# A change to a kernel

A Trainium2 kernel in raw Bass. Each change is traced through the code before it is run; then its result is given, and at the end why.

## The inputs

From the reference program:

~~~python
kernel_name = 'mk_vit_tower_postln_d1_tok_img768_r4_a96de0'
~~~

The reference program's inputs, by name, type and shape:

~~~text
x: float32 [64, 3, 518, 518]
L0_tok_cls_token: float32 [1, 1, 192]
L0_tok_W: float32 [192, 6912]
L0_tok_b: float32 [192]
L0_attn_U_Q: float32 [96, 192]
L0_attn_V_Q: float32 [192, 96]
L0_attn_U_K: float32 [96, 192]
L0_attn_V_K: float32 [192, 96]
L0_attn_U_V: float32 [96, 192]
L0_attn_V_V: float32 [192, 96]
L0_attn_bias_q: float32 [192]
L0_attn_bias_k: float32 [192]
L0_attn_bias_v: float32 [192]
L0_attn_M_U: float32 [16, 64]
L0_attn_M_V: float32 [64, 16]
L0_ffn_Wr: float32 [192, 8]
L0_ffn_br: float32 [8]
L0_ffn_Wfc: float32 [8, 192, 768]
L0_ffn_bfc: float32 [8, 768]
L0_ffn_Wproj: float32 [8, 768, 192]
L0_ffn_bproj: float32 [8, 192]
~~~

## The kernel

This version passes the check below. Parts that the changes do not touch are left out, as marked.

~~~python
from contextlib import ExitStack
import numpy as np
import concourse.bass as bass
from concourse import mybir
F32 = mybir.dt.float32
I32 = mybir.dt.int32
ALU = mybir.AluOpType
ACT = mybir.ActivationFunctionType
AXX = mybir.AxisListType.X
P = 128
N = 518
HALF = N // 2
# ... lines 13 to 16 left out
NL = 6
LEFT = [0, 129, 130, HALF, 388, 389]
FOLD = np.arange(1, P + 1)
FOLDED = [FOLD, HALF - FOLD, HALF + FOLD, N - FOLD]
B, C, E = 64, 3, 192
IMAGES = B * C
STAGE = 48
BINS, BINSZ = 16, 2304
JC = BINSZ // P
JP = JC // 2
DOUBLES = V * V * 2
MIXED = 4
PAIRS = BINS // 2
PAIR_ORDER = [PAIRS - 1] + list(range(PAIRS - 1))
LOW, MID, TOP = 42, 70, KEEP + 1
# ... lines 32 to 35 left out
EH = E // 2
S = BINS + 1
T = S * B
HEADS, HD, RANK, RM = 12, 16, 96, 64
HH = HEADS // 2
EXPERTS, FF = 8, 768
FC = FF // P
TILES = -(-T // P)
EPS = 1e-5
def parity_trig(pos):
    a = 2 * np.pi / N * np.asarray(pos, np.float64)[:, None]
    fe, fo = 2 * np.arange(NE), 2 * np.arange(NE) + 1
    t = np.stack([np.cos(a * fe), np.cos(a * fo), np.sin(a * fe), np.sin(a * fo)], 1)
# ... lines 49 to 65 left out
        for after in MIXED_AFTER:
# ... lines 67 to 119 left out
def dft_phase(nc, d, scratch, weight, rows, ident, spare, last_mags):
# ... lines 121 to 132 left out
    LOW = P // XB
    MH = P // 2
    assert STAGES % 2 == 0 and PARTS < STEPS - 1 and NU * PARTS == V
    with ExitStack() as ctx:
        sb = lambda n, s: ctx.enter_context(nc.sbuf_tensor(n, s, F32))
        ps = lambda n: ctx.enter_context(nc.psum_tensor(n, [P, 512], F32))
        sem = lambda n: ctx.enter_context(nc.semaphore(n))
# ... lines 140 to 164 left out
        full_in, tables_in = sem("full_in"), sem("tables_in")
# ... lines 166 to 182 left out
        rooted = sem("rooted")
# ... lines 184 to 188 left out
        def _(sp):
# ... lines 190 to 195 left out
            def load_low(n, i):
                rows = bass.ds(n, 1) if not isinstance(n, int) else slice(n, n + 1)
# ... lines 198 to 209 left out
            for m in range(XB):
                at = m * LOW
                sp.dma_start(low[at + NL:at + 2 * NL, 0, :], d["left"]).then_inc(tables_in, 16)
                sp.dma_start(low[at:at + NL, 1, :], d["left"]).then_inc(tables_in, 16)
# ... lines 214 to 237 left out
            for s in range(STAGES):
# ... lines 239 to 260 left out
                if s:
                    sp.wait_ge(rooted, s * STAGE)
# ... lines 263 to 271 left out
        def _(pe):
# ... lines 273 to 308 left out
            def leftovers(base, peeled):
# ... lines 310 to 313 left out
                for t in range(2):
                    for slot in range(XB):
                        rows = slice(slot * LOW, slot * LOW + 2 * NL)
# ... lines 317 to 341 left out
            pe.wait_ge(tables_in, 16 * 2 * XB)
# ... lines 343 to 347 left out
        def _(dve):
# ... lines 349 to 358 left out
            def fold_columns(n, j, peeled):
# ... lines 360 to 365 left out
                for k, op in ((0, ALU.add), (1, ALU.subtract)):
                    ins = nc.vector.tensor_tensor(
                        fold_x[:, i, 2 * k:2 * k + 2].rearrange("p a u -> p (a u)"), a, b, op)
                ins.then_inc(folded_x, 1)
            def combine(n, j, peeled):
# ... lines 371 to 376 left out
                nc.vector.tensor_tensor(parts[:, i, 1], a, b, ALU.add).then_inc(parts_done, 1)
# ... lines 378 to 387 left out
            for m in range(LB):
# ... lines 389 to 392 left out
                for side, lines in enumerate((pre_c[:, m], pre_r[:, m])):
                    nc.vector.tensor_tensor(pre_f[:, i, side, 0:2], lines[:, 0:2], lines[:, 2:4], ALU.add)
                    ins = nc.vector.tensor_tensor(pre_f[:, i, side, 2:4], lines[:, 0:2], lines[:, 2:4],
                                                  ALU.subtract)
                ins.then_inc(pre_folded, 1)
# ... lines 398 to 407 left out
        def _(act):
# ... lines 409 to 415 left out
            def copy_high(n, j, peeled):
# ... lines 417 to 420 left out
                nc.scalar.copy(high[:, i], rows_ps[i][1][:, 0:2 * U]).then_inc(high_copied, 1)
# ... lines 422 to 429 left out
            def square(n, j, peeled):
                i = j % 2
                act.wait_ge(parts_done, n + 1)
                if not peeled:
                    act.wait_ge(added, n - 1)
                nc.scalar.activation(squares[:, i].rearrange("p w u -> p (w u)"),
                                     parts[:, i].rearrange("p w u -> p (w u)"), ACT.Square)\
                    .then_inc(squared, 1)
            def root(n, j, half, at):
                one = slice(at, at + 1) if isinstance(at, int) else bass.ds(at, 1)
                dst = mags[half][0:V, :, :, one].rearrange("p u s a -> p s (u a)")
                nc.scalar.activation(dst, power2[:, j % 2].rearrange("p (s u) -> p s u", s=2), ACT.Sqrt)\
                    .then_inc(rooted, 1)
# ... lines 443 to 469 left out
        def _(pool):
            def add(n, j, peeled):
                i = j % 2
                pool.wait_ge(squared, n + 1)
                if not peeled:
                    pool.wait_ge(rooted, n - 1)
                ins = nc.gpsimd.tensor_tensor(power2[:, i].rearrange("p (w v) -> p w v", w=2),
                                              squares[:, i, :, 0:V], squares[:, i, ::-1, V:U], ALU.add)
                ins.then_inc(added, 1)
# ... lines 479 to 483 left out
GB = 16
NBG = B // GB
GROUPS = 2 * NBG
HS = HH * S
GC = GB * S
QP = 32
QI = P // QP
# ... lines 491 to 493 left out
RB = 4
def head_masks():
    f, r = np.arange(EH) // HD, np.arange(HS) // S
    of_head = (f[:, None] == np.arange(HH)).astype(np.float32)
# ... lines 498 to 504 stand in the diff
        gathered = sb("gathered", [P, JP, 2, 2 * IMAGES])
        by_sign = sb("by_sign", [P, RB, 2, 2 * IMAGES])
        code = sb("code", [EH, 2, S])
        tok_bias = sb("tok_bias", [EH, 2])
        cls = sb("cls", [EH, 2])
        offset = sb("offset", [EH, 2, S])
        pair_rows = sb("pair_rows", [P, E])
        tokens = sb("tokens", [EH, 2, S, B])
        down = sb("down", [EH, 3, 2, RANK])
        up = sb("up", [RANK, 3, E])
        bias = sb("bias", [EH, 3, 2])
# ... lines 516 to 524 left out
        qm = sb("qm", [EH, 2, B * S + QP])
        k = sb("k", [EH, 2, B, S])
        k_rows = sb("k_heads", [P, 2 * GB * HS])
        k_heads = k_rows[0:EH].rearrange("p (g b h s) -> p g b h s", g=2, b=GB, h=HH)
        fix = k_rows[:, 0:2 * MIXED * 2 * IMAGES].rearrange("p (f n w) -> p f n w", f=MIXED, n=2)
        shared = last_mags.rearrange("p u s i -> p (u s i)")
        low_heads = shared[0:RANK, 0:2 * GB * HS].rearrange("p (g b h s) -> p g b h s", g=2, b=GB, h=HH)
        v_heads = shared[0:HS, 2 * GB * HS:2 * GB * (HS + 2 * EH)]\
            .rearrange("p (g b h f) -> p g b h f", g=2, b=GB, h=2)
        top = sb("top", [P, GROUPS, GB // QI, HH])
        total = sb("total", [P, GROUPS, GB // QI, HH])
        probs = sb("head_probs", [P, 2, GB // QI, HH, S])
# ... lines 537 to 556 stand in the diff
        mixed_in = [sem(f"mixed_in{f}") for f in range(MIXED)]
        mixed_out = [sem(f"mixed_out{f}") for f in range(MIXED)]
        tile_end, first_use = radial_rows()[1:]
        _, block_end, mixed_base, _ = power_layout()
        loads = [(code, "code"), (tok_bias, "tok_b"), (cls, "cls"), (down, "down"), (up, "up"),
                 (bias, "bias"), (m_u, "m_u"), (m_v, "m_v"), (of_head, "of_head"),
# ... lines 563 to 568 left out
        images = lambda bg: slice(bg * GB, (bg + 1) * GB)
        of = lambda bg: slice(bg * GC, (bg + 1) * GC)
# ... lines 571 to 578 left out
        def _(sp):
            for n, (vs, us) in enumerate(FLUSH_BLOCKS):
                power = power_block(scratch["power"], n)[IMAGES // STAGE - 1]
                sp.dma_start(power[0].rearrange("v u s i -> v u (s i)"),
                             last_mags[vs, us].rearrange("v u s i -> v u (s i)")).then_inc(block_out[n], 16)
                for sign in range(2):
                    sp.dma_start(power[1, :, :, sign], last_mags[vs, us, 1 - sign]).then_inc(block_out[n], 16)
# ... lines 586 to 590 left out
            for name, dst in tables.items():
                sp.dma_start(dst[:], d[name]).then_inc(tables_in, 16)
            sp.wait_ge(tables_in, 16 * len(tables))
        @block.gpsimd
        def _(pool):
# ... lines 596 to 603 left out
            def gather(dst, column, signal, end):
                nc.gpsimd.indirect_dma_start(
                    dst, None, scratch["power"][0:end],
                    bass.IndirectOffsetOnAxis(ap=rows[:, column:column + 1], axis=0)).then_inc(signal, 16)
# ... lines 608 to 622 left out
        def _(pe):
# ... lines 624 to 671 left out
            def pair(p, first):
                acc = bank[6 * (p % 2)][:, 0:E]
# ... lines 674 to 695 left out
            def values(v):
                bg = v // 2
                pe.wait_ge(low_spread, bg + 1)
                for i in range(v % 2 * (GB // 2), (v % 2 + 1) * (GB // 2)):
                    n = bg * (GB // 2) + i // 2
                    if i % 2 == 0 and n >= 3:
                        pe.wait_ge(v_copied, n - 2)
# ... lines 703 to 719 left out
            def turned(g):
                pe.wait_ge(weights_done, g + 1)
                if g:
                    pe.wait_ge(probs_copied, g)
# ... lines 724 to 727 left out
                mm.then_inc(turned_mm, 1)
            def weighted(g):
                bg, h = divmod(g, 2)
                pe.wait_ge(v_copied, (bg + 1) * (GB // 2))
                pe.wait_ge(probs_copied, g + 1)
                if g:
                    pe.wait_ge(out_copied, g)
                for i in range(GB):
                    at_q, at_f = i % QI * QP, i // QI * EH
                    mm = nc.tensor.matmul(bank[5][at_q:at_q + QP, at_f:at_f + EH],
                                          probs_t[:, g % 2, i // QI, i % QI], v_heads[:, bg % 2, i, h],
                                          start=True, stop=True)
                mm.then_inc(weighted_mm, 1)
            def back(g):
                pe.wait_ge(out_copied, g + 1)
                if g:
                    pe.wait_ge(residual_done, g)
                for c in range(GB // QI):
# ... lines 746 to 781 stand in the diff
                    weighted(g - 1)
                if g + 1 < GROUPS:
                    values(g + 1)
                if g < GROUPS:
# ... lines 786 to 809 stand in the diff
                if n >= RB:
                    act.wait_ge(chunk_used, n - RB + 1)
                src = gathered[:, j].rearrange("p n (g s i) -> p s n g i", s=2, i=STAGE)
                for k in range(2):
                    ins = nc.scalar.copy(by_sign[:, n % RB, k].rearrange("p (n g i) -> p n g i", n=2, i=STAGE),
                                         src[:, k])
                ins.then_inc(parted, 1)
            def copy_rows(c):
# ... lines 818 to 820 left out
                nc.scalar.copy(pair_rows[:], bank[6 * ((c - 1) % 2)][:, 0:E]).then_inc(pair_copied, 1)
# ... lines 822 to 841 left out
            def spread_low(bg):
                if bg >= 2:
                    act.wait_ge(v_mm, (bg - 1) * (GB // 2))
                src = low_v[:, :, images(bg)].rearrange("p (o s) b -> p b o s", o=1)
                nc.scalar.copy(low_heads[:, bg % 2], src.to_broadcast([RANK, GB, HH, S]))\
                    .then_inc(low_spread, 1)
            def exp(g):
                act.wait_ge(shifted, g + 1)
                x = probs[:, g % 2].rearrange("p c h s -> p (c h s)")
                nc.scalar.activation(x, x, ACT.Exp).then_inc(exp_done, 1)
            def copy_out(g):
                act.wait_ge(weighted_mm, g + 1)
# ... lines 854 to 859 stand in the diff
            for g in range(GROUPS):
                if g + 1 < GROUPS:
# ... lines 862 to 867 stand in the diff
                nc.scalar.copy(probs_t[:, g % 2].rearrange("p c a q -> p (c a q)"), bank[3][0:HS, :])\
# ... lines 869 to 885 stand in the diff
            V_.memset(ones[:], 1.0 / E).then_inc(ones_set, 1)
            V_.memset(h1[:, :, T:], 0.0).then_inc(pad_set, 1)
            V_.memset(qm[:, :, B * S:], 0.0).then_inc(pad_set, 1)
            by_position = lambda a: a.rearrange("p (b s) -> p s b", s=S)
            dve.wait_ge(weights_in, 16 * len(loads))
            for h in range(2):
                V_.tensor_scalar(offset[:, h, 1:S], code[:, h, 1:S], tok_bias[:, h:h + 1], None, ALU.add)
                ins = V_.tensor_scalar(offset[:, h, 0:1], code[:, h, 0:1], cls[:, h:h + 1], None, ALU.add)
            ins.then_inc(offset_done, 1)
            dve.wait_ge(mixer_mm, 1)
            V_.scalar_tensor_tensor(out=mixer[:], in0=bank[5][0:EH, 0:EH], scalar=float(HD) ** -0.5,
                                    in1=feat_feat[:], op0=ALU.mult, op1=ALU.mult).then_inc(mixer_done, 1)
            dve.wait_ge(offset_done, 1)
            V_.tensor_copy(tokens[:, :, 0, :], offset[:, :, 0:1].to_broadcast([EH, 2, B])).then_inc(tokens_done, 1)
            for c in range(PAIRS + 1):
                n = width(c)
                if c:
                    dve.wait_ge(turn_mm, c)
                    for h in range(2):
                        o = offset[:, h, at(c)].rearrange("p (s o) -> p s o", o=1).to_broadcast([EH, 2, B])
                        ins = V_.tensor_tensor(tokens[:, h, at(c)], wide(bank[1][0:EH, h * P:(h + 1) * P]), o,
                                               ALU.add)
                    ins.then_inc(tokens_done, 1)
# ... lines 909 to 913 left out
                for h in range(2):
                    V_.tensor_scalar(q[:, h, 0:n], bank[3][0:EH, h * P:h * P + n], bias[:, 0, h:h + 1], None,
                                     ALU.add)
                    ins = V_.tensor_scalar(k[:, h].rearrange("p b s -> p s b")[:, at(c)],
                                           wide(bank[3][0:EH, (2 + h) * P:(2 + h) * P + n]),
                                           bias[:, 1, h:h + 1], None, ALU.add)
                ins.then_inc(up_copied, 1)
                dve.wait_ge(qm_mm, c + 1)
                for h in range(2):
                    ins = V_.tensor_copy(by_position(qm[:, h, 0:B * S])[:, at(c)],
                                         wide(bank[4][0:EH, h * P:h * P + n]))
                ins.then_inc(qm_copied, 1)
# ... lines 926 to 935 left out
            def less_top(g):
# ... lines 937 to 940 left out
                if g >= 2:
                    dve.wait_ge(turned_mm, g - 1)
                V_.tensor_tensor(probs[:, g % 2], x, along(top[:, g]), ALU.subtract).then_inc(shifted, 1)
            def weights(g):
                dve.wait_ge(exp_done, g + 1)
                V_.tensor_reduce(total[:, g], probs[:, g % 2], AXX, ALU.add).then_inc(summed, 1)
                dve.wait_ge(summed, g + 1)
                V_.reciprocal(total[:, g], total[:, g]).then_inc(inverted, 1)
                dve.wait_ge(inverted, g + 1)
                V_.tensor_tensor(probs[:, g % 2], probs[:, g % 2], along(total[:, g]), ALU.mult)\
                    .then_inc(weights_done, 1)
            def value_rows(v):
                bg = v // 2
                for i in range(v % 2 * (GB // 4), (v % 2 + 1) * (GB // 4)):
                    n = bg * (GB // 2) + i
                    dve.wait_ge(v_mm, n + 1)
                    if i == 0 and bg >= 2:
                        dve.wait_ge(weighted_mm, 2 * bg - 2)
                    mask = row_feat[:].rearrange("p (o f) -> p o f", o=1).to_broadcast([HS, 4, EH])
                    V_.tensor_tensor(v_heads[:, bg % 2, 2 * i:2 * i + 2].rearrange("p b h f -> p (b h) f"),
                                     value_bank[n % 3][0:HS, 0:2 * E].rearrange("p (a f) -> p a f", a=4),
                                     mask, ALU.mult).then_inc(v_copied, 1)
            def residual(g):
# ... lines 964 to 1007 stand in the diff
                if g + 2 < GROUPS:
# ... lines 1009 to 1022 stand in the diff
REST = E - P
PICKS = 2 * TILES
LOT = 6
def routing_tables():
    before = np.triu(np.ones((P, P), np.float32), 1)
    count = np.arange(EXPERTS, dtype=np.float32)
    rows = {
        "counts": np.broadcast_to(count, (TILES, EXPERTS)),
        "limits": np.broadcast_to(P * np.arange(TILES, dtype=np.float32), (EXPERTS, TILES)),
        "upto": np.tril(np.ones((EXPERTS, EXPERTS), np.float32)),
# ... lines 1033 to 1050 left out
def expert_tables():
    return {
        "w_router": [EH, 2, EXPERTS], "before": [P, P], "b_proj": [EXPERTS, E],
        "b_router": [P, TILES, EXPERTS],
        "counts": [P, TILES, EXPERTS],
        "limits": [P, EXPERTS, TILES],
        "upto": [P, EXPERTS, EXPERTS],
        "tile_no": [P, NT, EXPERTS],
        "valid": [P, TILES, EXPERTS],
# ... lines 1060 to 1066 stand in the diff
    full = T // P
    pieces = [(t, min(t + TG, full), P) for t in range(0, full, TG)] + [(full, TILES, T - full * P)]
    assert TILES == full + 1 and full % TG
    RT = [P, TILES, EXPERTS]
    with ExitStack() as ctx:
        sb = lambda n, s, t=F32: ctx.enter_context(nc.sbuf_tensor(n, s, t))
        sem = lambda n: ctx.enter_context(nc.semaphore(n))
        all_ones = sb("all_ones", [P, P])
# ... lines 1075 to 1081 stand in the diff
        ahead = sb("ahead", [P, TILES + 1, EXPERTS])
        need = sb("need", [P, EXPERTS, TILES])
        tri = sb("tri", [P, EXPERTS, EXPERTS])
# ... lines 1085 to 1101 left out
        w_proj = sb("w_proj", [P, XT, FC, E])
        b_fc = sb("b_fc", [P, XT, FC])
        slot_rows = sb("slot_rows", [P, XT, 2 * P])
        moments = sb("moments", [P, TILES, 6])
        mean_var = sb("mean_var", [P, TILES, 2])
        features = sb("features", [P, 2, 2, P])
        hidden = sb("hidden", [P, 2, FC, P])
# ... lines 1109 to 1119 stand in the diff
        x_in = [sem(f"e_x_in{i}") for i in range(XT)]
        y_out = [sem(f"e_y_out{i}") for i in range(XT)]
        y_in = [sem(f"e_y_in{i}") for i in range(TILES // TG)]
        block = ctx.enter_context(nc.Block())
        @block.sync
        def _(sp):
            def load(j, i):
                at = bass.ds(j, 1) if not isinstance(j, int) else slice(j, j + 1)
                e = sp.value_load(owner[0:1, at], min_val=0, max_val=EXPERTS - 1)
                one = bass.ds(e, 1)
                sp.dma_start(w_fc[:, i], d["w_fc"][one].rearrange("a p c f -> (a p) c f")).then_inc(w_in[i], 16)
# ... lines 1131 to 1140 stand in the diff
            with sp.Fori(0, NT // XT - 1) as k:
                for i in range(XT):
                    j = sp.snap(k * XT + i)
# ... lines 1144 to 1149 left out
            for t0, t1, r in pieces:
                src = scratch["results"][2 * t0 * P:2 * (t0 * P + (t1 - t0) * r)]
                sp.dma_start(results[0:r, t0:t1].rearrange("p t k e -> p t (k e)"),
                             src.rearrange("(t p k) e -> p t (k e)", p=r, k=2)).then_inc(y_in[t0 // TG], 16)
            rows_out = out.rearrange("b s e -> (b s) e")
            for t0, t1, r in pieces:
                sp.wait_ge(out_ready, t0 // TG + 1)
                sp.dma_start(rows_out[t0 * P:t0 * P + (t1 - t0) * r].rearrange("(t p) e -> p t e", p=r),
                             acc[0:r, t0:t1]).then_inc(out_left, 16)
            sp.wait_ge(out_left, 16 * len(pieces))
        @block.gpsimd
        def _(pool):
            def gather(j):
                i = j % XT
                if j >= XT:
                    pool.wait_ge(feat_mm, j - XT + 1)
# ... lines 1166 to 1172 stand in the diff
            pool.wait_ge(listed, 2)
            for j in range(NT):
# ... lines 1175 to 1178 left out
                nc.gpsimd.indirect_dma_start(
                    scratch["results"], bass.IndirectOffsetOnAxis(ap=slot_dest[:, j:j + 1], axis=0),
# ... lines 1181 to 1194 stand in the diff
            nc.tensor.matmul(bank[1][:, 0:TILES * EXPERTS], before[:], both, start=True, stop=True)
            nc.tensor.matmul(bank[1][:, 256:256 + TILES * EXPERTS], all_ones[:], both, start=True, stop=True)\
                .then_inc(rank_mm, 1)
            pe.wait_ge(routed, 2)
            for t in range(TILES):
                mm = nc.tensor.transpose(bank[4 + t // 4][0:EXPERTS, t % 4 * P:(t % 4 + 1) * P], gate[:, t], ident[:])
                if t % 4 == 3 or t == TILES - 1:
                    mm.then_inc(turn_mm, 1)
            for t in range(TILES):
                pe.wait_ge(turned, t // 4 + 1)
                mm = nc.tensor.matmul(base_bank[t // 2][:, t % 2 * E:(t % 2 + 1) * E],
# ... lines 1206 to 1217 left out
            pe.wait_ge(rows_copied, TILES)
# ... lines 1219 to 1265 left out
        @block.scalar
        def _(act):
# ... lines 1268 to 1275 stand in the diff
                nc.scalar.copy(gate_t[:, 4 * g * P:4 * g * P + n], bank[4 + g][0:EXPERTS, 0:n]).then_inc(turned, 1)
            def gelu(j, i, peeled):
# ... lines 1278 to 1280 left out
                for f in range(FC):
                    if f == 0:
                        act.wait_ge(fc_mm, j + 1)
                    nc.scalar.activation(hidden[:, q, f], bank[2 + 2 * q + f // 3][:, f % 3 * P:(f % 3 + 1) * P],
                                         ACT.Gelu_apprx_tanh, bias=b_fc[:, i, f:f + 1]).then_inc(fc_act, 1)
# ... lines 1286 to 1290 left out
            for g in range(TILES // TG):
                act.wait_ge(std_in, g + 1)
                v = mean_var[:, g * TG:(g + 1) * TG, 1]
                nc.scalar.activation(v, v, ACT.Sqrt).then_inc(std_done, 1)
        @block.vector
        def _(dve):
            step = [0]
            def then(ins):
                step[0] += 1
                ins.then_inc(chain, 1)
# ... lines 1301 to 1310 left out
            V_.tensor_tensor(probs[:], logits[:], tok(stat[:, 0]), ALU.subtract).then_inc(exp_in, 1)
            dve.wait_ge(exp_done, 1)
# ... lines 1313 to 1327 left out
            V_.tensor_tensor(picked[:], rest[:], valid[:], ALU.mult).then_inc(routed, 1)
# ... lines 1329 to 1334 left out
            V_.tensor_tensor(gate[:], gate[:], rest[:], ALU.add).then_inc(routed, 1)
            dve.wait_ge(rank_mm, 1)
# ... lines 1337 to 1368 left out
            V_.tensor_tensor(one_entry[:, :, :, 2], column[:],
                             picks(stat[:, 4:6].rearrange("p k t -> p (k t)"), NT), ALU.mult).then_inc(entered, 1)
            for n in range(0, PICKS, LOT):
                V_.tensor_tensor(one_lane[:, n:n + LOT],
                                 lane_of[:, n:n + LOT].rearrange("p (n o) -> p n o", o=1).to_broadcast([P, LOT, P]),
                                 shared(tables["lane"][:], LOT, P), ALU.is_equal).then_inc(entered, 1)
# ... lines 1375 to 1378 left out
            then(V_.scalar_tensor_tensor(out=vacant[:], in0=entry[:, :, 0], scalar=0.0, in1=tables["unused"][:],
                                         op0=ALU.is_equal, op1=ALU.mult))
            V_.scalar_tensor_tensor(out=slot_dest[:], in0=entry[:, :, 0], scalar=-1.0, in1=vacant[:],
                                    op0=ALU.add, op1=ALU.add).then_inc(listed, 1)
            dve.wait_ge(rows_copied, TILES)
            for u, b in enumerate(base_bank):
# ... lines 1385 to 1391 stand in the diff
                dve.wait_ge(feat_mm, j + 1)
                if not peeled:
# ... lines 1394 to 1396 left out
            def copy_result(j, i):
# ... lines 1398 to 1400 left out
                V_.tensor_scalar(result[:, i], bank[6 + i % 2][:, 0:E], slot_gate[:, j:j + 1], None, ALU.mult)\
# ... lines 1402 to 1408 left out
            for g in range(TILES // TG):
                tiles = range(g * TG, (g + 1) * TG)
                dve.wait_ge(y_in[g], 16 * sum(t0 // TG == g for t0, t1, r in pieces))
                for k in range(2):
                    for t in tiles:
                        a = acc[0:tile_rows[t], t]
                        ins = V_.tensor_tensor(a, a, results[0:tile_rows[t], t, k], ALU.add)
                    then(ins)
                for t in tiles:
                    ins = V_.bn_stats(moments[:, t], acc[:, t])
                then(ins)
                for t in tiles:
                    ins = V_.bn_aggr(mean_var[:, t], moments[:, t])
                then(ins)
                v = mean_var[:, tiles.start:tiles.stop, 1]
                V_.tensor_scalar(v, v, EPS, None, ALU.add).then_inc(std_in, 1)
                dve.wait_ge(std_done, g + 1)
                then(V_.reciprocal(v, v))
                for t in tiles:
                    ins = V_.tensor_scalar(acc[:, t], acc[:, t], mean_var[:, t, 0:1], mean_var[:, t, 1:2],
                                           ALU.subtract, ALU.mult)
                ins.then_inc(out_ready, 1)
def vit_tower(nc, d, out):
    scratch = {
        "power": nc.dram_tensor("power", [power_layout()[3], 2 * IMAGES], F32).ap(),
        "left_cols": nc.dram_tensor("left_cols", [IMAGES, NL, U], F32).ap(),
        "left_rows": nc.dram_tensor("left_rows", [IMAGES, NL, U], F32).ap(),
        "token_rows": nc.dram_tensor("token_rows_dram", [TILES * P, 2 * P], F32).ap(),
        "results": nc.dram_tensor("results_dram", [2 * T + SLOTS, E], F32).ap(),
    }
    with ExitStack() as ctx:
        sb = lambda n, s: ctx.enter_context(nc.sbuf_tensor(n, s, F32))
# ... lines 1441 to 1446 stand in the diff
            weight = until_tokens.enter_context(nc.sbuf_tensor("weight", [P, JC, C, E], F32))
            rows = until_tokens.enter_context(nc.sbuf_tensor("rows", [P, BINS * JP + 2 * MIXED], I32))
# ... lines 1449 to 1456 stand in the diff
    flat = x.reshape(B * C, N, N)
    src = np.array([b * C + c for b, c in order])
    rows = np.concatenate(FOLDED)
    main = np.empty((IMAGES, P, 4, 4 * P), np.float32)
    cols = np.empty((IMAGES, NL, 4, P), np.float32)
    for n, k in enumerate(src):
        image = flat[k]
        picked = image[rows]
        main[n] = picked[:, rows].reshape(4, P, 4 * P).transpose(1, 0, 2)
        cols[n] = picked[:, LEFT].T.reshape(NL, 4, P)
# ... lines 1467 to 1515 left out
~~~

## The check

Each version is built for the chip and then run in the instruction-level simulator with its race detector on. The run must end, and the outputs must be finite and agree with the reference within bounds. A version can fail by a data race, a semaphore race, a deadlock, NaN or inf, wrong values, a read of memory that it has not written, or a refusal by the build. The simulator fills memory that was never written with NaN and refuses most reads of bytes that still belong to an earlier tile. The race detector takes semaphore waits and drains, with what follows from them, as order. Queue order serves between TensorE's matmuls and transposes, except in the row-tile case below; on another engine it does not order a compute instruction's write after an earlier compute instruction's read, whatever the distance. It also counts as data races, when nothing orders them, two engines on one PSUM bank and 32-partition quadrant, reads included; two matmuls from different row tiles of one tiling mode into one bank and quadrant; and two Pool instructions in which different Q7 cores both read or both write the same 16 partitions, the cores being counted from each operand's start partition. A wait on an engine's compute instruction covers its earlier compute instructions. Most reads of SBUF or PSUM bytes last written under another tensor's name are refused, padding included.

## Change 1, to the kernel above

~~~diff
--- before.py
+++ after.py
@@ -498,7 +498,7 @@
     feat_feat = (f[:, None] == f).astype(np.float32)
     row_feat = (r[:, None] == f).astype(np.float32)
     return of_head, feat_feat, row_feat
-def token_attention_phase(nc, d, scratch, weight, rows, ident, tables, last_mags, h1, logits):
+def token_attention_phase(nc, d, scratch, weight, rows, ident, tables, last_mags, h1, token_rows, token_scale, logits):
     with ExitStack() as ctx:
         sb = lambda n, s, t=F32: ctx.enter_context(nc.sbuf_tensor(n, s, t))
         sem = lambda n: ctx.enter_context(nc.semaphore(n))
@@ -537,20 +537,21 @@
         probs_t = sb("head_probs_t", [HS, 2, GB // QI, QI, QP])
         out_rows = sb("out_rows", [P, GB // QI * EH])
         ones = sb("ones", [EH, EH])
-        sq = sb("sq", [EH, 2, GC])
-        rstd = sb("rstd", [EH, NBG, GC])
+        router = sb("centred_router", [EH, 2, EXPERTS])
+        moments = sb("token_moments", [P, TILES, 6])
+        mean_var = sb("token_mean_var", [P, TILES, 2])
         bank = [ctx.enter_context(nc.psum_tensor(f"bank{i}", [P, 512], F32)) for i in range(8)]
         (weights_in, tables_in, pad_set, ones_set, parted, chunk_used, offset_done,
          pair_copied, turn_mm, tokens_done, mixer_mm, mixer_done, low_mm, low_qk_copied, low_v_copied, up_mm,
          up_copied, qm_mm, qm_copied, k_spread, low_spread, v_mm, v_copied, score_mm, top_done, shifted,
-         exp_done, summed, inverted, weights_done, turned_mm, probs_copied, weighted_mm, out_copied, out_mm, residual_done, mean_mm,
-         centred, sq_done, var_mm, var_read, rooted, rstd_done, normed, logits_mm, logits_done) = [
+         exp_done, summed, inverted, weights_done, turned_mm, probs_copied, weighted_mm, out_copied, out_mm, residual_done, router_mm,
+         router_done, tile_mm, tile_copied, moments_done, merged, std_in, std_done, scaled, logits_mm, logits_done) = [
              sem(n) for n in (
                  "weights_in tables_in pad_set ones_set parted chunk_used offset_done "
                  "pair_copied turn_mm tokens_done mixer_mm mixer_done low_mm low_qk_copied low_v_copied up_mm up_copied "
                  "qm_mm qm_copied k_spread low_spread v_mm v_copied score_mm top_done shifted exp_done summed inverted "
-                 "weights_done turned_mm probs_copied weighted_mm out_copied out_mm residual_done mean_mm centred sq_done var_mm var_read rooted "
-                 "rstd_done normed logits_mm logits_done").split()]
+                 "weights_done turned_mm probs_copied weighted_mm out_copied out_mm residual_done router_mm router_done "
+                 "tile_mm tile_copied moments_done merged std_in std_done scaled logits_mm logits_done").split()]
         value_bank = (bank[0], bank[1], bank[6])
         chunk_in = [sem(f"chunk_in{j}") for j in range(JP)]
         block_out = [sem(f"block_out{n}") for n in range(len(FLUSH_BLOCKS))]
@@ -746,36 +747,35 @@
                     mm = nc.tensor.matmul(bank[4][0:EH, c * P:(c + 1) * P], out_rows[:, c * EH:(c + 1) * EH],
                                           ident[:], start=True, stop=True)
                 mm.then_inc(out_mm, 1)
-            def mean(bg):
+            def centre_router():
                 pe.wait_ge(ones_set, 1)
-                pe.wait_ge(residual_done, 2 * bg + 2)
-                if bg:
-                    pe.wait_ge(var_read, bg)
+                pe.wait_ge(tables_in, 16 * len(tables))
                 for h in range(2):
-                    mm = nc.tensor.matmul(bank[7][0:EH, 0:GC], ones[:],
-                                          tokens[:, h, :, images(bg)].rearrange("p s b -> p b s"),
+                    mm = nc.tensor.matmul(bank[7][0:EH, 0:EXPERTS], ones[:], tables["w_router"][:, h],
                                           start=h == 0, stop=h == 1)
-                mm.then_inc(mean_mm, 1)
-            def variance(bg):
-                pe.wait_ge(centred, bg + 1)
-                pe.wait_ge(sq_done, bg + 1)
+                mm.then_inc(router_mm, 1)
+            def token_tile(t):
+                pe.wait_ge(residual_done, 2 * -(-min((t + 1) * P, T) // GC))
+                if t == 0:
+                    pe.wait_ge(router_done, 1)
+                if t >= 2:
+                    pe.wait_ge(tile_copied, t - 1)
                 for h in range(2):
-                    mm = nc.tensor.matmul(bank[7][0:EH, 0:GC], ones[:], sq[:, h],
-                                          start=h == 0, stop=h == 1)
-                mm.then_inc(var_mm, 1)
-            def route(lo, hi):
-                pe.wait_ge(normed, -(-min(hi * P, T) // GC))
-                for t in range(lo, hi):
-                    for h in range(2):
-                        mm = nc.tensor.matmul(bank[5][:, t * EXPERTS:(t + 1) * EXPERTS],
-                                              h1[:, h, t * P:(t + 1) * P], tables["w_router"][:, h],
-                                              start=h == 0, stop=h == 1)
+                    at_row = t % 2 * E + h * EH
+                    mm = nc.tensor.matmul(bank[7][:, at_row:at_row + EH], h1[:, h, t * P:(t + 1) * P],
+                                          ident[0:EH, 0:EH], start=True, stop=True)
+                mm.then_inc(tile_mm, 1)
+                for h in range(2):
+                    at_logit = 2 * E + t * EXPERTS
+                    mm = nc.tensor.matmul(bank[7][:, at_logit:at_logit + EXPERTS], h1[:, h, t * P:(t + 1) * P],
+                                          router[:, h], start=h == 0, stop=h == 1)
                 mm.then_inc(logits_mm, 1)
             pe.wait_ge(pad_set, 2)
             pe.wait_ge(qm_copied, PAIRS + 1)
             scores(0)
             values(0)
-            for g in range(GROUPS + 3):
+            centre_router()
+            for g in range(GROUPS + 1):
                 if g + 1 < GROUPS:
                     scores(g + 1)
                 if 1 <= g <= GROUPS:
@@ -786,24 +786,13 @@
                     turned(g)
                 if 1 <= g <= GROUPS:
                     back(g - 1)
-                if g >= 3 and g % 2:
-                    mean((g - 3) // 2)
-                if g == GROUPS + 1:
-                    pe.wait_ge(tables_in, 16 * len(tables))
-                    route(0, GC // P)
                 if g >= 4 and g % 2 == 0:
-                    variance((g - 4) // 2)
-            for bg in range(1, NBG):
-                route(bg * GC // P, (bg + 1) * GC // P if bg < NBG - 1 else TILES)
+                    token_tile(g - 4)
+                    token_tile(g - 3)
+            for t in range(GROUPS - 2, TILES):
+                token_tile(t)
         @block.scalar
         def _(act):
-            def square(bg):
-                act.wait_ge(centred, bg + 1)
-                if bg:
-                    act.wait_ge(var_mm, bg)
-                for h in range(2):
-                    ins = nc.scalar.activation(sq[:, h], h1[:, h, of(bg)], ACT.Square)
-                ins.then_inc(sq_done, 1)
             def part(p, j):
                 n = p * JP + j
                 act.wait_ge(chunk_in[j], 32 * (p + 1))
@@ -854,6 +843,9 @@
                 if g:
                     act.wait_ge(out_mm, g)
                 nc.scalar.copy(out_rows[:], bank[5][:, 0:GB // QI * EH]).then_inc(out_copied, 1)
+            def copy_tile(t):
+                act.wait_ge(tile_mm, t + 1)
+                nc.scalar.copy(token_rows[:, t], bank[7][:, t % 2 * E:t % 2 * E + E]).then_inc(tile_copied, 1)
             act.wait_ge(low_v_copied, PAIRS + 1)
             spread_low(0)
             exp(0)
@@ -862,6 +854,9 @@
                     exp(g + 1)
                 if g:
                     copy_out(g - 1)
+                if g >= 5 and g % 2:
+                    copy_tile(g - 5)
+                    copy_tile(g - 4)
                 act.wait_ge(turned_mm, g + 1)
                 if g >= 2:
                     act.wait_ge(weighted_mm, g - 1)
@@ -869,17 +864,11 @@
                     .then_inc(probs_copied, 1)
                 if g % 2 == 0 and g // 2 + 1 < NBG:
                     spread_low(g // 2 + 1)
-                if g >= 4 and g % 2 == 0:
-                    square((g - 4) // 2)
             copy_out(GROUPS - 1)
-            square(NBG - 2)
-            def root(bg):
-                act.wait_ge(var_read, bg + 1)
-                nc.scalar.activation(rstd[:, bg], rstd[:, bg], ACT.Sqrt).then_inc(rooted, 1)
-            for bg in range(NBG - 1):
-                root(bg)
-            square(NBG - 1)
-            root(NBG - 1)
+            for t in range(GROUPS - 4, TILES):
+                copy_tile(t)
+            act.wait_ge(std_in, 1)
+            nc.scalar.activation(mean_var[:, :, 1], mean_var[:, :, 1], ACT.Sqrt).then_inc(std_done, 1)
         @block.vector
         def _(dve):
             V_ = nc.vector
@@ -964,44 +953,24 @@
                 bg, h = divmod(g, 2)
                 dve.wait_ge(out_mm, g + 1)
                 t = tokens[:, h, :, images(bg)].rearrange("p s b -> p b s")
-                V_.scalar_tensor_tensor(out=t, in0=bank[4][0:EH, :].rearrange("p (b q) -> p b q", q=QP)[:, :, 0:S],
+                V_.scalar_tensor_tensor(out=h1[:, h, of(bg)].rearrange("p (b s) -> p b s", s=S), in0=bank[4][0:EH, :].rearrange("p (b q) -> p b q", q=QP)[:, :, 0:S],
                                         scalar=bias[:, 2, h:h + 1], in1=t, op0=ALU.add, op1=ALU.add)\
                     .then_inc(residual_done, 1)
-            def centre(bg):
-                dve.wait_ge(mean_mm, bg + 1)
-                dve.wait_ge(residual_done, 2 * bg + 2)
-                for h in range(2):
-                    ins = V_.tensor_tensor(h1[:, h, of(bg)].rearrange("p (b s) -> p b s", s=S),
-                                           tokens[:, h, :, images(bg)].rearrange("p s b -> p b s"),
-                                           bank[7][0:EH, 0:GC].rearrange("p (b s) -> p b s", s=S), ALU.subtract)
-                ins.then_inc(centred, 1)
-            def variance(bg):
-                dve.wait_ge(var_mm, bg + 1)
-                V_.tensor_scalar(rstd[:, bg], bank[7][0:EH, 0:GC], EPS, None, ALU.add).then_inc(var_read, 1)
-            def norm(bg):
-                dve.wait_ge(rooted, bg + 1)
-                dve.wait_ge(centred, bg + 1)
-                V_.reciprocal(rstd[:, bg], rstd[:, bg]).then_inc(rstd_done, 1)
-                dve.wait_ge(rstd_done, bg + 1)
-                for h in range(2):
-                    x = h1[:, h, of(bg)]
-                    ins = V_.tensor_tensor(x, x, rstd[:, bg], ALU.mult)
-                ins.then_inc(normed, 1)
+            def tile_moments(t):
+                dve.wait_ge(tile_copied, t + 1)
+                V_.bn_stats(moments[:, t], token_rows[:, t]).then_inc(moments_done, 1)
             dve.wait_ge(qm_copied, PAIRS + 1)
             spread_k(0)
             spread_k(1)
             less_top(0)
             value_rows(0)
             weights(0)
-            for g in range(GROUPS + 3):
-                if 2 <= g < GROUPS + 2:
+            dve.wait_ge(router_mm, 1)
+            mean_weight = bank[7][0:EH, 0:EXPERTS].rearrange("p (h e) -> p h e", h=1).to_broadcast([EH, 2, EXPERTS])
+            V_.tensor_tensor(router[:], tables["w_router"][:], mean_weight, ALU.subtract).then_inc(router_done, 1)
+            for g in range(GROUPS + 2):
+                if g >= 2:
                     residual(g - 2)
-                if g >= 4 and g % 2 == 0:
-                    centre((g - 4) // 2)
-                if g >= 5 and g % 2:
-                    variance((g - 5) // 2)
-                if g == GROUPS + 1:
-                    norm(0)
                 if g + 1 < GROUPS:
                     less_top(g + 1)
                     value_rows(g + 1)
@@ -1009,14 +978,30 @@
                     spread_k(g + 2)
                 if g + 1 < GROUPS:
                     weights(g + 1)
-            for bg in range(1, NBG):
-                if bg == NBG - 1:
-                    variance(bg)
-                norm(bg)
-            dve.wait_ge(logits_mm, NBG)
-            V_.tensor_tensor(logits[:], bank[5][:, 0:TILES * EXPERTS].rearrange("p (t e) -> p t e", e=EXPERTS),
-                             tables["b_router"][:], ALU.add).then_inc(logits_done, 1)
+                if g >= 6 and g % 2 == 0:
+                    tile_moments(g - 6)
+                    tile_moments(g - 5)
+            for t in range(GROUPS - 4, TILES):
+                tile_moments(t)
+            dve.wait_ge(moments_done, TILES)
+            for t in range(TILES):
+                ins = V_.bn_aggr(mean_var[:, t], moments[:, t])
+            ins.then_inc(merged, 1)
+            dve.wait_ge(merged, 1)
+            V_.tensor_scalar(mean_var[:, :, 1], mean_var[:, :, 1], EPS, None, ALU.add).then_inc(std_in, 1)
+            dve.wait_ge(std_done, 1)
+            V_.reciprocal(token_scale[:, 0], mean_var[:, :, 1]).then_inc(scaled, 1)
+            dve.wait_ge(scaled, 1)
+            V_.scalar_tensor_tensor(out=token_scale[:, 1], in0=mean_var[:, :, 0], scalar=-1.0, in1=token_scale[:, 0],
+                                    op0=ALU.mult, op1=ALU.mult).then_inc(scaled, 1)
+            dve.wait_ge(logits_mm, TILES)
+            by_token = token_scale[:, 0].rearrange("p (t o) -> p t o", o=1).to_broadcast([P, TILES, EXPERTS])
+            V_.tensor_tensor(logits[:], bank[7][:, 2 * E:2 * E + TILES * EXPERTS]
+                             .rearrange("p (t e) -> p t e", e=EXPERTS), by_token, ALU.mult).then_inc(logits_done, 1)
             dve.wait_ge(logits_done, 1)
+            V_.tensor_tensor(logits[:], logits[:], tables["b_router"][:], ALU.add).then_inc(logits_done, 1)
+            dve.wait_ge(logits_done, 2)
+            dve.wait_ge(scaled, 2)
 NT = (2 * T - EXPERTS) // P + EXPERTS
 SLOTS = NT * P
 TG = 3
@@ -1060,7 +1045,7 @@
         "sent": [P, 2, TILES, 2],
         "starts": [P, NT], "lane": [P, P], "unused": [P, NT],
     }
-def expert_phase(nc, d, h1, logits, ident, tables, scratch, out):
+def expert_phase(nc, d, token_rows, token_scale, logits, ident, tables, scratch, out):
     XT = 4
     assert NT % XT == 0 and TILES % TG == 0
     tile_rows = [min(P, T - t * P) for t in range(TILES)]
@@ -1075,7 +1060,7 @@
         before, b_proj = tables["before"], tables["b_proj"]
         counts, limits, upto, tile_no, valid = [tables[n] for n in "counts limits upto tile_no valid".split()]
         acc = sb("acc", [P, TILES, E])
-        send = sb("send", [P, TILES, 2 * P])
+        send = sb("send", [P, TILES, E])
         results = sb("results", [P, TILES, 2, E])
         (probs, far, best_one, next_one, rest, picked, gate, slot_of, of_slot) = [sb(n, RT) for n in (
             "probs far best_one next_one rest picked gate slot_of of_slot").split()]
@@ -1109,11 +1094,11 @@
         result = sb("result", [P, XT, E])
         bank = [ctx.enter_context(nc.psum_tensor(f"ebank{i}", [P, 512], F32)) for i in range(8)]
         base_bank = (bank[0], bank[7], bank[4], bank[5], bank[6])
-        (rows_mm, rows_copied, exp_in, exp_done, routed, rank_mm,
+        (rows_copied, exp_in, exp_done, routed, rank_mm,
          turn_mm, turned, base_mm, based, owned, rows_left, entered, listed_mm, listed, feat_mm, feat_copied, fc_mm, fc_act,
          proj_mm, proj_copied, chain, std_in, std_done, out_ready, out_left, ones_set) = [
              sem("e_" + n) for n in (
-                 "rows_mm rows_copied exp_in exp_done routed rank_mm "
+                 "rows_copied exp_in exp_done routed rank_mm "
                  "turn_mm turned base_mm based owned rows_left entered listed_mm listed feat_mm feat_copied fc_mm fc_act "
                  "proj_mm proj_copied chain std_in std_done out_ready out_left ones_set").split()]
         w_in = [sem(f"e_w_in{i}") for i in range(XT)]
@@ -1131,10 +1116,11 @@
                 sp.dma_start(b_fc[:, i], d["b_fc"][one].rearrange("a p f -> (a p) f")).then_inc(w_in[i], 16)
                 sp.dma_start(w_proj[:, i], d["w_proj"][one].rearrange("a p c f -> (a p) c f"))\
                     .then_inc(w_in[i], 16)
-            token_rows = scratch["token_rows"].rearrange("(t p) e -> p t e", p=P)
+            slot_source = scratch["token_rows"].rearrange("(t p) e -> p t e", p=P)
             for t in range(0, TILES, TG):
                 sp.wait_ge(rows_copied, t + TG)
-                sp.dma_start(token_rows[:, t:t + TG], send[:, t:t + TG]).then_inc(rows_left, 16)
+                sp.dma_start(slot_source[:, t:t + TG, 0:E], send[:, t:t + TG]).then_inc(rows_left, 16)
+                sp.dma_start(slot_source[:, t:t + TG, E:], send[:, t:t + TG, P:]).then_inc(rows_left, 16)
             sp.wait_ge(owned, 1)
             for i in range(XT):
                 load(i, i)
@@ -1166,7 +1152,7 @@
                 nc.gpsimd.indirect_dma_start(
                     slot_rows[:, i], None, scratch["token_rows"],
                     bass.IndirectOffsetOnAxis(ap=slot_token[:, j:j + 1], axis=0)).then_inc(x_in[i], 16)
-            pool.wait_ge(rows_left, 16 * (TILES // TG))
+            pool.wait_ge(rows_left, 32 * (TILES // TG))
             pool.wait_ge(listed, 1)
             for j in range(XT):
                 gather(j)
@@ -1181,14 +1167,6 @@
                     result[:, i], None).then_inc(y_out[i], 16)
         @block.tensor
         def _(pe):
-            for t in range(TILES):
-                if t >= 2:
-                    pe.wait_ge(rows_copied, t - 1)
-                for h in range(2):
-                    nc.tensor.matmul(bank[2 + t % 2][:, h * EH:(h + 1) * EH], h1[:, h, t * P:(t + 1) * P],
-                                     ident[0:EH, 0:EH], start=True, stop=True)
-                nc.tensor.matmul(bank[2 + t % 2][:, E:2 * P], h1[:, 1, t * P:(t + 1) * P],
-                                 ident[0:EH, EH - REST:EH], start=True, stop=True).then_inc(rows_mm, 1)
             pe.wait_ge(ones_set, 1)
             pe.wait_ge(routed, 1)
             both = picked[:].rearrange("p t e -> p (t e)")
@@ -1268,8 +1246,8 @@
             act.wait_ge(exp_in, 1)
             nc.scalar.activation(probs[:], probs[:], ACT.Exp).then_inc(exp_done, 1)
             for t in range(TILES):
-                act.wait_ge(rows_mm, t + 1)
-                nc.scalar.copy(send[:, t], bank[2 + t % 2][:, 0:2 * P]).then_inc(rows_copied, 1)
+                nc.scalar.activation(send[:, t], token_rows[:, t], ACT.Identity, bias=token_scale[:, 1, t:t + 1],
+                                     scale=token_scale[:, 0, t:t + 1]).then_inc(rows_copied, 1)
             for g in range(-(-TILES // 4)):
                 n = min(4, TILES - 4 * g) * P
                 act.wait_ge(turn_mm, g + 1)
@@ -1385,7 +1363,7 @@
                 tiles = slice(2 * u, min(2 * u + 2, TILES))
                 n = tiles.stop - tiles.start
                 dve.wait_ge(base_mm, u + 1)
-                V_.tensor_tensor(acc[:, tiles], b[:, 0:n * E].rearrange("p (t e) -> p t e", t=n), send[:, tiles, 0:E],
+                V_.tensor_tensor(acc[:, tiles], b[:, 0:n * E].rearrange("p (t e) -> p t e", t=n), send[:, tiles],
                                  ALU.add).then_inc(based, 1)
             def copy_features(j, i, peeled):
                 q = i % 2
@@ -1441,6 +1419,7 @@
         ident = sb("ident", [P, P])
         h1 = sb("h1", [EH, 2, TILES * P])
         token_rows = sb("token_rows", [P, TILES, E])
+        token_scale = sb("token_scale", [P, 2, TILES])
         logits = sb("logits", [P, TILES, EXPERTS])
         tables = {name: sb(name + "_table", shape) for name, shape in expert_tables().items()}
         with ExitStack() as until_tokens:
@@ -1449,8 +1428,9 @@
             last_mags = until_tokens.enter_context(nc.sbuf_tensor("last_mags", [P, V, 2, STAGE], F32))
             dft_phase(nc, d, scratch, weight, rows, ident, token_rows[:].rearrange("p t e -> p (t e)"),
                       last_mags[:])
-            token_attention_phase(nc, d, scratch, weight, rows, ident, tables, last_mags[:], h1, logits)
-        expert_phase(nc, d, h1, logits, ident, tables, scratch, out)
+            token_attention_phase(nc, d, scratch, weight, rows, ident, tables, last_mags[:], h1, token_rows,
+                                  token_scale, logits)
+        expert_phase(nc, d, token_rows, token_scale, logits, ident, tables, scratch, out)
 def layout(x, L0_tok_cls_token, L0_tok_W, L0_tok_b, **w):
     x = np.asarray(x)
     order = [((b - B // 2) % B, (c - C // 2) % C) for b in range(B) for c in range(C)]
~~~

### Trace

1. Hunks in order.
- Signature: `token_rows` and `token_scale` are passed in.
- Buffers: `sq` and `rstd` go; `router`, `moments`, `mean_var` come. Semaphores are renamed.
- PE: `mean`, `variance`, `route` become `centre_router` and `token_tile`, all in `bank[7]`. The loop shrinks to GROUPS + 1.
- ACT: `square` and `root` become `copy_tile` and one Sqrt.
- DVE: the residual goes to `h1`; `centre`, `variance`, `norm` become `tile_moments` and a scale tail; `logits` gets two ops.
- Expert phase: `send` is [P, TILES, E], two DMAs per lot with a wait of 32 per lot, PE row transposes removed, and ACT writes `send` by Identity with pointer scale and bias.
- `vit_tower`: allocates `token_scale`.

2. Constants: S = 17, T = 1088, TILES = 9, GB = 16, NBG = 4, GROUPS = 8, GC = 272, E = 192, EH = 96. Bank 7 holds rows of even tiles in columns 0–191, rows of odd tiles in 192–383, and logits at 384 + 8t, ending at 456. This fits 512 columns.

3. Space: `sq` and `rstd` free 2176 + 4352 bytes. The new buffers of this phase take 64 + 216 + 72, and `token_scale` takes 72. `send` shrinks from 256 to 192 columns. Growth is negative.

4. Is the new mathematics right? The residual leaves un-normalised x in `h1`. `router` is w minus the mean of w over features, since `ones` holds 1/E and both halves accumulate. So x·router equals (x − mean)·w, and multiplying by 1/std gives the normalised logit before `b_router`. `token_scale[:, 1]` is −mean/std, so Identity(scale·x + bias) is the layer norm. The values agree.

5. Does `centre_router` read ready data? It waits `ones_set` and `tables_in` at its full count. DVE waits `router_mm` 1 before reading bank 7 and the table, and `token_tile(0)` waits `router_done` 1 before PE rewrites the bank. Whether an earlier omitted part uses bank 7 near that point cannot be seen in the printed lines.

6. Residual waits: `2 * -(-min((t + 1) * P, T) // GC)` gives 2, 2, 4, 4, 6, 6, 8, 8, 8 for t = 0 to 8. Tile 1 ends at row 256, inside group 0's 272. Tile 2 ends at 384, inside 544. Tile 8 also reads the pad from T, and PE waited `pad_set` 2. These reads are ordered.

7. Can the loops deadlock? PE does tiles 0, 1 at g = 4, tiles 2, 3 at g = 6, tiles 4, 5 at g = 8, then 6, 7, 8. ACT copies 0, 1 at g = 5, 2, 3 at g = 7, then 4 to 8 after `copy_out(7)`. DVE takes moments 0, 1 at the end of g = 6, 2, 3 at the end of g = 8, the rest afterwards. PE at g = 6 needs `weights_done` 7, from DVE g = 5, and `weights(7)` precedes `tile_moments(0)` in DVE g = 6. No cycle shows.

8. PSUM on bank 7, first trip. Can ACT's `copy_tile(0)` read while PE still writes the bank? `tile_mm` is raised before the logits matmuls of the same tile, so `act.wait_ge(tile_mm, t + 1)` alone does not cover them. However, ACT at g = 5 has first run `copy_out(4)`, waiting `weighted_mm` 5, and `weighted(4)` sits in PE iteration 5, after `token_tile(0)` and `token_tile(1)`. That wait covers all of their matmuls, so tiles 0 and 1 are clear on this side.

9. Other side: `token_tile(2)` waits only `tile_copied` 1, while `copy_tile(1)` might still read. PE in iteration 6 has passed `turned(6)` and `weighted(5)`; the latter waits `probs_copied` 6. ACT raises that in iteration 5 after `copy_tile(1)`. The order holds. Tiles 2, 3 likewise: ACT g = 7 `copy_out(6)` waits `weighted_mm` 7 from PE iteration 7, and PE iteration 8's `weighted(7)` waits `probs_copied` 8, raised after `copy_tile(3)`.

10. Last trip. PE g = 8 issues `weighted(7)`, `back(7)`, `token_tile(4)`, `token_tile(5)`. ACT after its loop does `copy_out(7)`, waiting `weighted_mm` 8, which precedes tile 4. It then waits `tile_mm` 5 in `copy_tile(4)`. Once the two row matmuls of tile 4 complete, ACT reads `bank[7][:, 0:192]` on all partitions. PE meanwhile goes straight to `nc.tensor.matmul(bank[7][:, at_logit:...` of tile 4, with no wait between.

11. Does anything hold PE further? `token_tile(5)` waits `tile_copied` 4, already satisfied by tiles 0–3, and `residual_done` 6. So its writes into columns 192–383 of bank 7 also stand unordered with `copy_tile(4)`. Tile 6 waits `tile_copied` 5 and thus may write while `copy_tile(5)` reads. The two column halves act as a double buffer, but they share one bank and all four quadrants. The Trainium skill's PSUM page says a TensorE write and a ScalarE read in one bank and quadrant collide even at disjoint columns, and that guarding must go by bank. The check counts exactly this pair as a data race. This is a finding.

12. Remaining places. DVE's final read of bank 7 waits `logits_mm` 9 and, through `std_done` and the moments, every copy; it is safe. `first_mm` on the logits clears bits of the bank, but each h pair is consecutive and row tiles are complete groups, so no sum is lost. `bn_aggr` waits `moments_done` 9. `token_rows` is written in all 192 columns before `bn_stats`. In the expert phase, `send[:, ..., P:]` is 64 columns into 192–255, matching REST, and 32 per lot matches two DMAs. Identity takes [P, 1] pointers, which ScalarE allows.

13. Weighing: operands are legal, the arithmetic holds, and no deadlock is visible. The main loop happens to order bank 7 through the attention semaphores, but the tail tiles 4 to 8 lose that cover. The unordered PE write beside the ACT read exists on every schedule, since no semaphore relates `copy_tile(4)` to tile 4's logits matmuls. The forecast is a data race on PSUM bank 7.

Verdict before the run: it fails with a data race (chance of passing: 4 in 100).

### Result

The version failed with a data race.

~~~text
PsumBankConflict: PSUM bank conflict (core 0): Activation READ(bank7) and the earlier PE WRITE(bank7) both use PSUM bank 7, partitions 0-31, and nothing orders them: the earlier instruction is PE instruction #10729 and engine Activation is only synchronized with PE instructions through #10723.
Prior Instruction I-4274 :  PE Matmult out=[dt.float32@bank7_set+424:[[512, 128], [1, 8]]] in=[dt.float32@centred_router_set+8:[[16, 96], [1, 8]], dt.float32@h1_set+1792:[[2304, 96], [1, 128]]] start_tensor_calc=False stop_tensor_calc=True tile_size=(128, 128) tile_position=(0, 0)  update:S[logits_mm]++1
Current Instruction I-4711 : ACT TensorCopy wait:S[tile_mm]>=5 out=[dt.float32@token_rows_set+768:[[1728, 128], [1, 192]]] in=[dt.float32@bank7_set:[[512, 128], [1, 192]]]  update:S[tile_copied]++1
~~~

## Trying a fix

Steps 10 and 11 found this. I-4711 is `copy_tile(4)` after `tile_mm` 5, reached at PE #10723; I-4274, PE #10729, is tile 4's logits matmul (424 - 384 = 5 * 8). Both directions of `bank[7]` need waits; a wait for every preceding copy would deadlock odd tiles 1 and 3.

~~~diff
--- before.py
+++ after.py
@@ -546,5 +546,5 @@
          up_copied, qm_mm, qm_copied, k_spread, low_spread, v_mm, v_copied, score_mm, top_done, shifted,
          exp_done, summed, inverted, weights_done, turned_mm, probs_copied, weighted_mm, out_copied, out_mm, residual_done, router_mm,
-         router_done, tile_mm, tile_copied, moments_done, merged, std_in, std_done, scaled, logits_mm, logits_done) = [
+         router_done, tile_copied, moments_done, merged, std_in, std_done, scaled, logits_mm, logits_done) = [
              sem(n) for n in (
                  "weights_in tables_in pad_set ones_set parted chunk_used offset_done "
@@ -552,5 +552,5 @@
                  "qm_mm qm_copied k_spread low_spread v_mm v_copied score_mm top_done shifted exp_done summed inverted "
                  "weights_done turned_mm probs_copied weighted_mm out_copied out_mm residual_done router_mm router_done "
-                 "tile_mm tile_copied moments_done merged std_in std_done scaled logits_mm logits_done").split()]
+                 "tile_copied moments_done merged std_in std_done scaled logits_mm logits_done").split()]
         value_bank = (bank[0], bank[1], bank[6])
         chunk_in = [sem(f"chunk_in{j}") for j in range(JP)]
@@ -760,10 +760,9 @@
                     pe.wait_ge(router_done, 1)
                 if t >= 2:
-                    pe.wait_ge(tile_copied, t - 1)
+                    pe.wait_ge(tile_copied, t - t % 2 if t < GROUPS - 4 else t)
                 for h in range(2):
                     at_row = t % 2 * E + h * EH
                     mm = nc.tensor.matmul(bank[7][:, at_row:at_row + EH], h1[:, h, t * P:(t + 1) * P],
                                           ident[0:EH, 0:EH], start=True, stop=True)
-                mm.then_inc(tile_mm, 1)
                 for h in range(2):
                     at_logit = 2 * E + t * EXPERTS
@@ -845,5 +844,5 @@
                 nc.scalar.copy(out_rows[:], bank[5][:, 0:GB // QI * EH]).then_inc(out_copied, 1)
             def copy_tile(t):
-                act.wait_ge(tile_mm, t + 1)
+                act.wait_ge(logits_mm, t + 1)
                 nc.scalar.copy(token_rows[:, t], bank[7][:, t % 2 * E:t % 2 * E + E]).then_inc(tile_copied, 1)
             act.wait_ge(low_v_copied, PAIRS + 1)
~~~

Each copy now follows its tile's last matmul, and tiles 4 to 8 follow every earlier copy, so PE and ACT alternate on bank 7. Tiles 0 to 3 stay in pairs, ordered by `weighted_mm` and `probs_copied`. Tile 5 waits for copy 4, which needs only `weighted_mm` 8 and tile 4, both issued earlier, so no cycle arises. No space is added. The remaining risk is a hidden fault in the scale tail or expert phase; a pass is likely. Chance of passing: 85 in 100.

The patched version passed the check.

The pass shows that the two changed waits, with the attention waits for tiles 0 to 3, order `bank[7]` well enough for the check, and it shows no second fault; the patched version was not run on a chip. It cures the fault and gives up the tail's overlap of copying with the next tile. "is tile 4's logits matmul" is false: 5 * 8 marks tile 5, as does `h1` offset 1792 = 1152 + 5 * 128. "needs only" omits `copy_out(7)`'s wait on `out_mm` 7, raised by `back(6)`, also earlier.

## Why change 1 failed

The check's rule decides it: two engines on one bank and quadrant need an order, whatever their columns. Before the change, the reads of `mean` and `variance` results were fenced on `bank[7]` by `centred` and `var_read`, and `route` wrote logits to `bank[5]`. A chip would be exposed too: the Trainium skill's PSUM page says such a collision raises `PSUM_COLLISION` and returns wrong data. How often it would happen was not run.

The trace in hindsight. Steps 10 and 11 decided it. Step 10 followed tile 4's own logits matmuls; the message names tile 5's, although step 11 spoke of tile 5's writes into columns 192–383. Both pairs are unordered, and the cause is one.

Recounted: the residual waits 2, 2, 4, 4, 6, 6, 8, 8, 8 hold, as do the loop trips of steps 8 and 9 and the byte counts of step 3.

Step 5 left earlier use of bank 7 open on omitted lines; the patched version keeps `centre_router` unchanged and passes, which settles it for the check. That pass also supports steps 4, 7 and 12: the folded mean, the loop order and the `send` DMAs. No second fault was named.

To carry over. When a PSUM bank gets a second group of matmuls or alternating column halves, check each read by another engine against every matmul that writes the same bank and quadrants: waits, direct or through other work, must put the read after the earlier matmuls and before the later ones. Trace the trips after the main loop separately, since waits of other work that ordered the bank may end there.
